# A change to a kernel

A Trainium2 kernel in Tile for eight cores. Each change is traced through the code before it is run; then its result is given, and at the end why.

## The inputs

From the reference program:

~~~python
kernel_name = 'mk_vit_tower_d1_tok_img768_r4_71fe2c'
~~~

The reference program's inputs, by name, type and shape, before any split over the cores:

~~~text
x: bfloat16 [16, 3, 128, 128]
L0_tok_patch_w: bfloat16 [192, 3, 16, 16]
L0_tok_patch_b: bfloat16 [192]
L0_tok_ln_g: bfloat16 [192]
L0_tok_ln_b: bfloat16 [192]
L0_tok_qkv_w: bfloat16 [192, 576]
L0_tok_qkv_b: bfloat16 [576]
L0_tok_proj_w: bfloat16 [192, 192]
L0_tok_proj_b: bfloat16 [192]
L0_tok_ff1_w: bfloat16 [192, 768]
L0_tok_ff1_b: bfloat16 [768]
L0_tok_ff2_w: bfloat16 [768, 192]
L0_tok_ff2_b: bfloat16 [192]
L0_attn_w_in: bfloat16 [576, 192]
L0_attn_w_out: bfloat16 [192, 192]
L0_ffn_w_fc: bfloat16 [768, 192]
L0_ffn_b_fc: bfloat16 [768]
L0_ffn_w_proj: bfloat16 [192, 768]
L0_ffn_b_proj: bfloat16 [192]
L0_ffn_alpha_e: bfloat16 [3]
L0_ffn_alpha_r: bfloat16 [3]
~~~

## The kernel

This version passes the check below.

~~~python
import numpy as np
from concourse import mybir
import concourse.bass as bass
F32 = mybir.dt.float32
BF = mybir.dt.bfloat16
F16 = mybir.dt.float16
I16 = mybir.dt.int16
ALU = mybir.AluOpType
ACT = mybir.ActivationFunctionType
AX = mybir.AxisListType
ET = mybir.EngineType
MAGIC = 12582912.0
O16 = 1536.0
D = 192
FF = 768
NLE = "natural_log_exp_and_others"
def input_shard_spec():
    return {"x": (("core_a", "core_b", "hbm"), None, None, None)}
def _tables():
    c = np.zeros((128, D + 6), np.float32)
    pos = np.arange(64, dtype=np.float32)[:, None]
    i = np.arange(D // 2, dtype=np.float32)[None, :]
    ang = pos / np.power(np.float32(10000.0), 2.0 * i / D)
    pe = np.zeros((64, D), np.float32)
    pe[:, 0::2] = np.sin(ang)
    pe[:, 1::2] = np.cos(ang)
    c[:64, :D] = pe
    c[64:, :D] = pe
    par = (np.arange(128) // 16) % 2
    o = D
    for q in range(2):
        m = (par == q).astype(np.float32)
        c[:, o + q] = m
        c[:, o + 2 + q] = -O16 * m
    c[:, o + 4] = 1e-5
    b = np.zeros((128, 32 + FF), np.float32)
    b[:64, 0:16] = 1.0
    b[64:, 16:32] = 1.0
    for j in range(3):
        for t in range(2):
            for p in range(2):
                u = 2 * j + t
                b[4 * j + 2 * t + p, 32 + u * 128 + p * 64 : 32 + u * 128 + p * 64 + 64] = -1.0
    m = np.zeros((128, D + FF), np.float32)
    h = np.arange(FF)
    e = np.arange(D)
    for base in (0, 32):
        for a, E in enumerate((96, 144, 192)):
            for k, R in enumerate((2, 3, 4)):
                r = base + a * 3 + k
                m[r, :D] = e < E
                m[r, D:] = h < R * E
    return c, b, m
def kernel(tc, ins, outs):
    nc = tc.nc
    with tc.manual_schedule(engines={ET.PE, ET.Activation, ET.DVE, ET.Pool}):
        _body(tc, nc, ins, outs[0])
def _body(tc, nc, ins, out):
    V, S, P, T, SY = nc.vector, nc.scalar, nc.gpsimd, nc.tensor, nc.sync
    cn, bn, mn = _tables()
    bfnp = mybir.dt.np(BF)
    ctab = nc.inline_tensor(cn, name="ctab")
    btab = nc.inline_tensor(bn.astype(bfnp), name="btab")
    mtab = nc.inline_tensor(mn.astype(bfnp), name="mtab")
    with (
        tc.sbuf_pool(name="w", bufs=1) as wp,
        tc.sbuf_pool(name="act", bufs=1) as ap,
        tc.psum_pool(name="psS", bufs=3) as psS,
        tc.psum_pool(name="psH", bufs=2) as psH,
        tc.psum_pool(name="psD", bufs=1) as psD,
        tc.psum_pool(name="psA", bufs=2) as psA,
    ):
        def sb(shape, dt, name):
            return ap.tile(list(shape), dt, name=name)
        def wt(shape, dt, name):
            return wp.tile(list(shape), dt, name=name)
        def pa(shape, dt=F32):
            return psA.tile(list(shape), dt, name="pa", tag="pa")
        def ph(shape=(128, 512), dt=F32):
            return psH.tile(list(shape), dt, name="hp", tag="hp")
        def pq():
            return [psS.tile([128, 512], F32, name="sp", tag="sp") for _ in range(3)]
        def ph2():
            ts = [ph(), ph()]
            return ts, (lambda u: ts[u // 3][:, (u % 3) * 128 : (u % 3) * 128 + 128])
        def flat(t_):
            return t_.rearrange("p a b -> p (a b)")
        def mm(o_, l, r, first, last=True):
            T.matmul(o_, lhsT=l, rhs=r, start=first, stop=last, skip_group_check=True)
        recvs = {}
        for k, n in (("c1", 2), ("cv", 2), ("c2", 3), ("c3", 1), ("c4", 2), ("c5", 2)):
            recvs[k] = sb([128, 32, n], F32, "recv_" + k)
        recv6 = sb([96, 8, 12], F32, "recv6")
        recv7 = sb([96, 8, 4], F32, "recv7")
        gath = [sb([128, 4, D], BF, f"gath{b}") for b in range(2)]
        X = wt([96, 8, 128], BF, "X")
        SY.dma_start(out=X[:], in_=ins["x"].rearrange("b c (g r) w -> (b c g) r w", r=8))
        idb = wt([128, 128], BF, "idb")
        pwn = [wt([96, FF], BF, f"pwn{t}") for t in range(2)]
        for t in range(2):
            (P if t else S).dma_start(out=pwn[t][:], in_=ins["L0_tok_patch_w"][t * 96 : t * 96 + 96].rearrange("p c h w -> p (c h w)"))
        S.preload_act_table_set(NLE)
        rows = wt([1, 2048], BF, "rows")
        pb = wt([128, D], BF, "pb")
        V.memset(pb[:], 0.0)
        P.dma_start(out=pb[0:1, :], in_=ins["L0_tok_patch_b"][:].unsqueeze(0))
        P.memset(idb[:], 1.0)
        P.affine_select(idb[:], idb[:], [[-1, 128]], ALU.is_equal, 0.0, base=0, channel_multiplier=1)
        prm = wt([96, 96], BF, "prm")
        for b in range(2):
            P.tensor_copy(prm[:].rearrange("p (c u b h) -> p b c u h", c=3, u=2, b=2)[:, b],
                          idb[0:96, 48 * b : 48 * b + 48].rearrange("p (c h u) -> p c u h", c=3, u=2))
        off = {}
        pos = 0
        def vec(pre, k):
            return ins["L0_" + pre + k][:].unsqueeze(0)
        def rowload(pre, k):
            nonlocal pos
            n = ins["L0_" + pre + k].shape[0]
            P.dma_start(out=rows[0:1, pos : pos + n], in_=vec(pre, k))
            off[k] = pos
            pos += n
        def row(k, a=0, n=None):
            return rows[0:1, off[k] + a : off[k] + a + n]
        def load(eng, src, shape, name, dt=BF):
            t_ = wt(shape, dt, name)
            eng.dma_start(out=t_[0 : src.shape[0]] if src.shape[0] != shape[0] else t_[:], in_=src)
            return t_
        def wsrc(key, pat, p):
            return ins[key].rearrange(pat, p=p)
        g_t = load(SY, ins["L0_tok_ln_g"][:].unsqueeze(0).to_broadcast([128, D]), [128, D], "g_t")
        lb_t = load(SY, ins["L0_tok_ln_b"][:].unsqueeze(0).to_broadcast([128, D]), [128, D], "lb_t")
        ct = load(SY, ctab[:], [128, cn.shape[1]], "ct", F32)
        ff1w = load(SY, wsrc("L0_tok_ff1_w", "(t p) f -> p t f", 96), [97, 2, FF], "ff1w")
        ff2w = load(SY, wsrc("L0_tok_ff2_w", "(t p) f -> p t f", 128), [128, 6, D], "ff2w")
        qkvw = load(SY, wsrc("L0_tok_qkv_w", "(t p) f -> p t f", 96), [97, 2, 3 * D], "qkvw")
        win = load(SY, wsrc("L0_attn_w_in", "(p t) f -> p t f", 96), [96, 6, D], "win")
        mt = load(SY, mtab[:], [128, mn.shape[1]], "mt")
        bt = load(SY, btab[:], [128, bn.shape[1]], "bt")
        wout = load(SY, wsrc("L0_attn_w_out", "(p t) f -> p t f", 96), [96, 2, D], "wout")
        projw = load(SY, wsrc("L0_tok_proj_w", "(t p) f -> p t f", 96), [97, 2, D], "projw")
        wfc = load(SY, wsrc("L0_ffn_w_fc", "(p t) f -> p t f", 128), [128, 6, D], "wfc")
        wpr = load(SY, wsrc("L0_ffn_w_proj", "(t p) f -> p t f", 96), [96, 2, FF], "wpr")
        P.dma_start(out=ff1w[96:97, 1, :], in_=vec("tok_", "ff1_b"))
        rowload("tok_", "ff2_b")
        P.dma_start(out=qkvw[96:97, 1, :], in_=vec("tok_", "qkv_b"))
        rowload("ffn_", "alpha_e")
        rowload("ffn_", "alpha_r")
        P.dma_start(out=projw[96:97, 1, :], in_=vec("tok_", "proj_b"))
        bfc = load(P, ins["L0_ffn_b_fc"].rearrange("(p t) -> p t", p=128), [128, 6], "bfc")
        rowload("ffn_", "b_proj")
        idf_t = wt([128, 128], F32, "idf")
        idf = idf_t[:]
        pe_t = ct[:, 0:D]
        o = D
        m01 = [ct[0:96, o + q : o + q + 1] for q in range(2)]
        mO = [ct[0:96, o + 2 + q : o + 3 + q] for q in range(2)]
        eps = ct[:, o + 4 : o + 5]
        oblk = bt[:, 0:32]
        dum = wt([128, 512], BF, "dum")
        V.memset(dum[:], 1.0)
        ones = wt([1, 128], BF, "ones")
        V.memset(ones[:], 1.0)
        vbd1 = sb([128, 2, D], BF, "vbd1")
        V.memset(vbd1[:], 0.0)
        vbd2 = sb([128, 2, D], BF, "vbd2")
        V.memset(vbd2[:], 0.0)
        cneg = wt([128, 128], F16, "cneg")
        V.memset(cneg[:], -O16)
        cneg_b = wt([128, 64], BF, "cneg_b")
        V.memset(cneg_b[:], -128.0)
        arow = wt([1, 128], F32, "arow")
        V.memset(arow[:], 0.0)
        one1 = wt([1, 1], F32, "one1")
        V.memset(one1[:], 1.0)
        ones64 = wt([128, 1], BF, "ones64")
        V.memset(ones64[:], 1.0)
        xt_tiles = {}
        for name in ("x0T", "yT", "c1T", "x1T", "zT", "z3T"):
            xt_tiles[name] = [sb([96, 128], BF, name + "0"), sb([97, 128], BF, name + "1")]
            if name != "zT":
                V.memset(xt_tiles[name][1][96:97, :], 1.0)
        nbig = wt([128, 1], F32, "nbig")
        V.memset(nbig[:], -1e30)
        mx = sb([128, 4], F32, "mx")
        V.memset(mx[:], 0.0)
        am4 = sb([128, 2], F32, "am4")
        V.memset(am4[:], 0.0)
        am5 = sb([128, 2], F32, "am5")
        V.memset(am5[:], 0.0)
        dps = psD.tile([128, 512], F32, name="dps")
        def warm(n, cols=512, after=None):
            if after is not None:
                T.matmul(dps[:, 0 : after.shape[1]], lhsT=idf[0 : after.shape[0]], rhs=after, start=True, stop=True, skip_group_check=True)
            for _ in range(n):
                T.matmul(dps[:, 0:cols], lhsT=dum[:, 0:128], rhs=dum[:, 0:cols], start=True, stop=True, skip_group_check=True)
        def copy_round(o_, src, scale, off_):
            S.activation(o_, src, ACT.Copy, bias=off_, scale=scale)
        def rstd_of(var, n, name):
            p = var.shape[0]
            ln_ = sb([p, n], F32, name + "_l")
            S.activation(ln_[:], var, ACT.Ln, bias=eps[0:p])
            rs = sb([p, n], F32, name + "_rs")
            S.activation(rs[:], ln_[:], ACT.Exp, scale=-0.5)
            return rs
        def ln_stats(src, name):
            st = sb([128, 6], F32, name + "_st")
            V.bn_stats(st[:], src)
            mv = sb([128, 2], F32, name + "_mv")
            V.bn_aggr(mv[:], st[:])
            return mv, rstd_of(mv[:, 1:2], 1, name)
        warm(5)
        pwT = [wt([128, 6, 96], BF, f"pwT{t}") for t in range(2)]
        XT = wt([128, 96, 8], BF, "XT")
        xp = pq()[0][:, 0:D]
        def pw_T(t, evac):
            tp = pa([128, 6, 96], BF)
            for k in range(6):
                T.transpose(tp[:, k, :], pwn[t][:, k * 128 : k * 128 + 128], idb[0:96, 0:96])
            evac(pwT[t][:], tp[:])
        Xw = X[:].rearrange("p r (w q) -> p w r q", q=16)
        Xp = []
        for i, (w0, nw, f) in enumerate(((0, 4, V.tensor_copy), (4, 2, S.copy), (6, 2, V.tensor_copy))):
            t_ = wt([96, nw, 8, 16], BF, f"Xp{i}")
            f(t_[:], Xw[:, w0 : w0 + nw])
            Xp += [t_[:, k].rearrange("p r q -> p (r q)") for k in range(nw)]
        for i in range(2):
            tp = ph([128, 4, 96])
            for w in range(4):
                mm(tp[:, w, :], Xp[4 * i + w], prm[:], w == 0)
            V.tensor_copy(XT[:, :, 4 * i : 4 * i + 4], tp[:].rearrange("p w n -> p n w"))
        pw_T(0, S.copy)
        pw_T(1, V.tensor_copy)
        mm(xp, dum[:, 0:128], pb[:], True, False)
        for t in range(2):
            for k in range(6):
                mm(xp[:, t * 96 : t * 96 + 96], XT[:, 16 * k : 16 * k + 16].rearrange("p n w -> p (n w)"), pwT[t][:, k, :], False, k == 5)
        bpe = wt([128, D], F32, "bpe")
        V.tensor_tensor(bpe[:], lb_t[:], pe_t, ALU.add)
        mv, rs = ln_stats(xp, "ln1")
        S.preload_act_table(ACT.Gelu_apprx_tanh)
        xg = sb([128, D], F32, "xg")
        V.scalar_tensor_tensor(xg[:], xp, mv[:, 0:1], g_t[:], ALU.subtract, ALU.mult)
        x0b = sb([128, D], BF, "x0b")
        V.scalar_tensor_tensor(x0b[:], xg[:], rs[:], bpe[:], ALU.mult, ALU.add)
        def evac2(src, name, split=True):
            o_ = xt_tiles[name]
            V.tensor_copy(o_[0][:], src[0][:])
            (S.copy if split else V.tensor_copy)(o_[1][0:96, :], src[1][:])
            return o_
        def transpose_bf(src, name, split=True):
            tp = [pa([96, 128], BF) for t in range(2)]
            for t in range(2):
                T.transpose(tp[t][:], src[:, t * 96 : t * 96 + 96], idb[:])
            return evac2(tp, name, split)
        def ff_hidden(xT, w1, name):
            ts, at = ph2()
            hT = sb([128, 6, 128], BF, name)
            for f in range(6):
                fs = slice(f * 128, f * 128 + 128)
                for kk in range(2):
                    mm(at(f), w1[0 : 96 + kk, kk, fs], xT[kk][:], f % 3 == 0 and kk == 0, kk == 1)
            for i in range(2):
                S.activation(flat(hT[:, 3 * i : 3 * i + 3, :]), ts[i][:, 0:384], ACT.Gelu_apprx_tanh)
            return hT
        V.tensor_copy(idf, idb[:])
        warm(6)
        x0T = transpose_bf(x0b, "x0T", False)
        warm(1)
        h0 = ff_hidden(x0T, ff1w, "h0")
        warm(1)
        S.preload_act_table_set(NLE)
        idh = wt([128, 128], F16, "idh")
        P.tensor_copy(idh[:], idb[:])
        cmx = ph
        def colmax(col, p, name):
            ps = cmx()[:, 0:128]
            T.transpose(ps[:, 0:p], col.to_broadcast([p, 128]), idf[0:p, 0:p])
            o_ = sb([128, 1], F32, name)
            jk = sb([128, p], F32, name + "_jk")
            V.tensor_scalar(jk[:], ps[:, 0:p], 1.0 / 127.0, 1e-8 / 127.0, ALU.mult, ALU.max, accum_out=o_[:])
            return o_
        ae = row("alpha_e", 0, 3).unsqueeze(2).to_broadcast([1, 3, 3])
        ar = row("alpha_r", 0, 3).unsqueeze(1).to_broadcast([1, 3, 3])
        wcol = [sb([96, 1], F32, f"wcol{i}") for i in range(2)]
        V.tensor_reduce(wcol[0][:], win[:], AX.XY, ALU.max, apply_absolute_value=True)
        for base in (0, 32):
            V.tensor_tensor(arow[:, base : base + 9].rearrange("p (a b) -> p a b", b=3), ae, ar, ALU.mult)
        yp = [pa([96, 128]) for t in range(2)]
        for t in range(2):
            mm(yp[t][:], row("ff2_b", t * 96, 96), ones[:], True, False)
        for f in range(6):
            if f == 3:
                swi = colmax(wcol[0][:], 96, "swi")
                iwi = sb([128, 1], F32, "iwi")
                V.reciprocal(iwi[:], swi[:])
                wq = sb([96, 6, D], F16, "wq")
                P.tensor_scalar(wq[:], win[:], iwi[0:96], O16, ALU.mult, ALU.add)
            for t in range(2):
                mm(yp[t][:], ff2w[:, f, t * 96 : t * 96 + 96], h0[:, f, :], False, f == 5)
        yT = evac2(yp, "yT", split=False)
        def headcols(w, t, par):
            return w[:, t, 2 * D : 3 * D].rearrange("p (h r d) -> p h r d", r=2, d=16)[:, :, par, :]
        def qkv_mms(xT, w, biased):
            qk = [ph([96, 2, 128]), ph([96, 2, 128])]
            vp = pa([128, 2, 96])
            kn = [96, 97 if biased else 96]
            for i in (1, 0):
                for t in range(2):
                    for kk in range(2):
                        mm(qk[i][:, t, :], w[0 : kn[kk], kk, i * D + t * 96 : i * D + t * 96 + 96], xT[kk][0 : kn[kk], :],
                           t == 0 and kk == 0, kk == 1)
            for par in range(2):
                for b in range(2):
                    for kk in range(2):
                        mm(vp[64 * par : 64 * par + 64, b, :], xT[kk][0 : kn[kk], b * 64 : b * 64 + 64],
                           headcols(w, kk, par)[0 : kn[kk]], b == 0 and kk == 0, kk == 1)
            return qk[0], qk[1], vp
        def scores(qT, kbd):
            sp = pq()
            for t in range(2):
                for b in range(2):
                    for j in range(3):
                        js = slice(32 * j, 32 * j + 32)
                        T.matmul(sp[j][64 * b : 64 * b + 64, t * 128 : t * 128 + 128], lhsT=qT[js, t, b * 64 : b * 64 + 64],
                                 rhs=kbd[js, t, b].rearrange("p r k -> p (r k)"), start=t == 0, stop=True, skip_group_check=True)
            return sp
        def av_j(cp, aT, vbd, j, first=True, last=True):
            for t in range(2):
                for b in range(2):
                    hp_ = 3 * t + j
                    T.matmul(cp[t][32 * j : 32 * j + 32, b * 64 : b * 64 + 64],
                             lhsT=vbd[:, b, hp_ * 32 : hp_ * 32 + 32],
                             rhs=aT(2 * j + t, b),
                             start=(first and b == 0), stop=last, skip_group_check=True)
        def av(cp, aT, vbd, first=True, last=True):
            for j in range(3):
                av_j(cp, aT, vbd, j, first, last)
        def vview(t_, par):
            return t_[64 * par : 64 * par + 64].rearrange("p b (h r d) -> p b h r d", r=2, d=16)[:, :, :, par, :]
        wqT = wt([96, 2, 3 * D], BF, "wqT")
        def wq_half(kk):
            tp = ph([96, 6, 96], F16)
            for t in range(6):
                T.transpose(tp[:, t, :], wq[:, t, kk * 96 : kk * 96 + 96], idh[0:96, 0:96])
            copy_round(wqT[:, kk, :].rearrange("p (e t) -> p t e", t=6), tp[:], 1.0, -O16)
        qp, kp, vp = qkv_mms(yT, qkvw, True)
        acp = pa([128, 1])
        mm(acp[:], arow[:], one1[:], True)
        kb1 = sb([96, 2, 2, 2, 64], BF, "kb1")
        kb1v = kb1[:].rearrange("p t b r k -> p (t b) r k")
        kv4 = kp[:].rearrange("p t (b k) -> p (t b) k", b=2)
        qT1 = sb([96, 2, 128], BF, "qT1")
        S.copy(qT1[:], qp[:])
        for par in range(2):
            V.tensor_scalar(kb1v[:, :, par, :], kv4, m01[par], None, ALU.mult)
        for par in range(2):
            S.copy(vview(vbd1, par), vp[64 * par : 64 * par + 64].rearrange("p b (h d) -> p b h d", d=16))
        wq_half(0)
        def transposed(sp, j):
            for t in range(2):
                for b in range(2):
                    js = slice(32 * j, 32 * j + 32)
                    c0 = 256 + t * 128 + b * 64
                    mm(sp[j][:, c0 : c0 + 64], kb1[js, t, b].rearrange("p r k -> p (r k)"), qT1[js, t, b * 64 : b * 64 + 64], False)
        sp1 = scores(qT1, kb1)
        transposed(sp1, 2)
        warm(1, 384)
        nm1 = sb([128, 12], BF, "nm1")
        for j in range(3):
            V.tensor_reduce(nm1[:, 4 * j : 4 * j + 4], sp1[j][:, 0:256].rearrange("p (u k) -> p u k", k=64), AX.X, ALU.max)
        transposed(sp1, 0)
        warm(1, 256)
        transposed(sp1, 1)
        nmp = pa([12, 128], BF)
        T.transpose(nmp[:], nm1[:], idb[:])
        warm(1, 256)
        nmT = sb([12, 128], BF, "nmT")
        V.tensor_copy(nmT[:], nmp[:])
        acol = wt([128, 1], F32, "acol")
        V.tensor_copy(acol[:], acp[:])
        for u in range(6):
            j, t = u // 2, u % 2
            mm(sp1[j][:, 256 + t * 128 : 384 + t * 128], bt[0:12, 32 + u * 128 : 160 + u * 128], nmT[:], False)
        flw = sb([128, 2], F32, "flw")
        V.tensor_scalar(flw[:], iwi[:].to_broadcast([128, 2]), 1e-8 / 127.0, None, ALU.mult)
        fk = sb([128, 1], F32, "fk")
        V.tensor_scalar(fk[:], iwi[:], iwi[:], 4e-8 / 127.0, ALU.mult, ALU.mult)
        sw2 = sb([128, 1], F32, "sw2")
        V.tensor_scalar(sw2[:], swi[:], swi[:], 0.25, ALU.mult, ALU.mult)
        flv = sb([128, 2], F32, "flv")
        V.memset(flv[:, 0:1], 1e-8 / 127.0)
        V.tensor_copy(flv[:, 1:2], flw[:, 0:1])
        warm(1, 384)
        aT1 = [sb([128, 2, 128], BF, f"aT1{i}") for i in range(3)]
        for i in range(3):
            S.activation(flat(aT1[i][:]), sp1[i][:, 256:512], ACT.Exp, scale=0.25)
        ahi = wt([128, 1], BF, "ahi")
        V.tensor_copy(ahi[:], acol[:])
        V.tensor_reduce(wcol[1][:], wout[:], AX.XY, ALU.max, apply_absolute_value=True)
        V.tensor_tensor(acol[32:64], acol[32:64], ahi[32:64], ALU.subtract)
        mo = wt([128, FF], BF, "mo")
        V.tensor_scalar(mo[:], mt[:, D:], acol[:], None, ALU.mult)
        dn1 = ph([96, 2, 128])
        cp1 = [pa([96, 128]) for t in range(2)]
        for j in range(3):
            for t in range(2):
                mm(dn1[32 * j : 32 * j + 32, t, :], oblk, aT1[j][:, t, :], t == 0)
            av_j(cp1, lambda u, b: aT1[u // 2][:, u % 2, b * 64 : b * 64 + 64], vbd1, j)
        rd1 = sb([96, 2, 128], F32, "rd1")
        S.activation(rd1[:], dn1[:], ACT.Ln)
        S.activation(rd1[:], rd1[:], ACT.Exp, scale=-1.0)
        S.preload_act_table(ACT.Gelu_apprx_tanh)
        x0 = sb([128, D], F32, "x0")
        V.scalar_tensor_tensor(x0[:], xg[:], rs[:], bpe[:], ALU.mult, ALU.add)
        w0m = wt([128, 6, D + 1], BF, "w0m")
        w1m = wt([96, 2, FF], BF, "w1m")
        mo6 = mo[:].rearrange("k (p t) -> k t p", t=6)
        def w0_mask(ps, g):
            for i in range(2):
                mm(ps[:, i * D : i * D + D], mo6[:, 2 * g + i, :], mt[:, 0:D], i == 0, True)
                mm(ps[:, 384 + i : 385 + i], mo6[:, 2 * g + i, :], ones64[:], False, True)
        def w0_mul(ps, g):
            gs = slice(2 * g, 2 * g + 2)
            V.tensor_tensor(w0m[:, gs, 0:D], wfc[:, gs, :], ps[:, 0:384].rearrange("p (a b) -> p a b", a=2), ALU.mult)
            V.tensor_tensor(w0m[:, gs, D], bfc[:, gs], ps[:, 384:386], ALU.mult)
        def w1_mask(ps, t, hh):
            mm(ps[0:96, 0:384], mt[:, t * 96 : t * 96 + 96], mo[:, hh * 384 : hh * 384 + 384], True)
        def w1_mul(ps, t, hh):
            hs = slice(hh * 384, hh * 384 + 384)
            V.tensor_tensor(w1m[:, t, hs], wpr[:, t, hs], ps[0:96, 0:384], ALU.mult)
        def w1_ev(ps, t, hh):
            hs = slice(hh * 384, hh * 384 + 384)
            msk = wt([96, 384], F32, f"msk{t}{hh}")
            S.copy(msk[:], ps[0:96, 0:384])
            P.tensor_tensor(w1m[:, t, hs], wpr[:, t, hs], msk[:], ALU.mult)
        w0T = wt([97, 2, FF], BF, "w0T")
        def w0_T(tp, t):
            n = 96 + t
            for f in range(6):
                T.transpose(tp[0:n, f, :], w0m[:, f, t * 96 : t * 96 + n], idb[:])
            S.copy(w0T[0:n, t, :].rearrange("p (e t) -> p t e", t=6), tp[0:n])
        w1T = wt([128, 6, D], BF, "w1T")
        def w1_T(tp, g):
            for f3 in range(3):
                f = g * 3 + f3
                for t in range(2):
                    T.transpose(tp[:, f3, t * 96 : t * 96 + 96], w1m[:, t, f * 128 : f * 128 + 128], idb[0:96, 0:96])
            S.copy(w1T[:, g * 3 : g * 3 + 3, :], tp[:])
        ps3 = pq()
        for g in range(3):
            w0_mask(ps3[g], g)
        warm(2)
        c1T = xt_tiles["c1T"]
        for t in range(2):
            V.tensor_tensor(c1T[t][0:96, :], cp1[t][:], rd1[:, t, :], ALU.mult)
        xt_ = [pa([96, 128]) for t in range(2)]
        for t in range(2):
            mm(xt_[t][:], idb[0:96, 0:96], x0T[t][0:96, :], True, False)
            for kk in range(2):
                mm(xt_[t][:], projw[0 : 96 + kk, kk, t * 96 : t * 96 + 96], c1T[kk][:], False, kk == 1)
        x1T = evac2(xt_, "x1T", split=False)
        warm(1)
        h1 = ff_hidden(x1T, ff1w, "h1")
        S.preload_act_table_set(NLE)
        x1p = pa([128, D])
        for kk in range(2):
            mm(x1p[:], c1T[kk][:], projw[0 : 96 + kk, kk, :], kk == 0, kk == 1)
        x1 = sb([128, D], F32, "x1")
        V.tensor_tensor(x1[:], x1p[:], x0[:], ALU.add)
        for g in range(2):
            w0_mul(ps3[g], g)
        x2p = pa([128, D])
        mm(x2p[:], ones[:], row("ff2_b", 0, D), True, False)
        for f in range(6):
            mm(x2p[:], h1[:, f, :], ff2w[:, f, :], False, f == 5)
        wq_half(1)
        x2 = sb([128, D], F32, "x2")
        V.tensor_tensor(x2[:], x2p[:], x1[:], ALU.add)
        b1s = wt([1, D], BF, "b1s")
        bufs = [r[:] for r in recvs.values()] + [recv6[:], recv7[:], gath[0][:], gath[1][:]]
        with tc.collective(replica_groups=[list(range(8))], shared_outs=bufs, sems=10) as cc:
            sems = list(cc.sems)
            def quad(cols, dst):
                n = dst.shape[1]
                V.tensor_reduce(dst, cols.unsqueeze(2).to_broadcast([128, n, 32]), AX.X, ALU.max, apply_transpose=True)
            def send(q, key):
                rv, n = recvs[key], q.shape[1]
                sem = sems.pop(0)
                src = q[0::32].unsqueeze(1).to_broadcast([4, 128, n])
                inc = cc.remote_dma_broadcast_einops(rv[:].rearrange("p (r a) n -> p r a n", a=4), src,
                                                     remote_sem=sem, repeat="R a p n -> S p R a n")
                g_ = sb([128, n if key in ("c1", "cv") else 1], F32, key + "_g")
                waited = []
                def recv(floor, cols=(0,)):
                    if not waited:
                        cc.wait_inc(sem, inc, acquire=[rv[:]])
                    waited.append(1)
                    for i in cols:
                        src = rv[:, :, i] if key in ("c1", "cv") else rv[:].rearrange("p x n -> p (x n)")
                        jk = sb([128, src.shape[1]], F32, f"{key}_jk{i}")
                        V.tensor_scalar(jk[:], src, 1.0 / 127.0, floor[:, i : i + 1], ALU.mult, ALU.max, accum_out=g_[:, i : i + 1])
                    return g_
                return recv
            def inv(g_, key):
                iv = sb([128, g_.shape[1]], F32, key + "_iv")
                V.reciprocal(iv[:], g_[:])
                return g_, iv
            def i16(t_):
                v = t_.bitcast(I16)
                if len(v.shape) == 2:
                    return v.rearrange("p (d z) -> p d z", z=2)[:, :, 0]
                return v.rearrange("p n (d z) -> p n d z", z=2)[:, :, :, 0]
            mv2, rs2 = ln_stats(x2[:], "ln2")
            w0_mul(ps3[2], 2)
            swo = colmax(wcol[1][:], 96, "swo")
            iwo = sb([128, 1], F32, "iwo")
            V.reciprocal(iwo[:], swo[:])
            ps3 = pq()
            for t in range(2):
                w1_mask(ps3[t], t, 0)
            warm(5)
            zb = sb([128, D], BF, "zb")
            V.tensor_scalar(zb[:], x2[:], mv2[:, 0:1], rs2[:], ALU.subtract, ALU.mult)
            zT = transpose_bf(zb, "zT")
            z = sb([128, D], F32, "z")
            V.tensor_scalar(z[:], x2[:], mv2[:, 0:1], rs2[:], ALU.subtract, ALU.mult)
            qp, kp, vp = qkv_mms(zT, wqT, False)
            V.tensor_reduce(mx[0:96, 1:2], kp[:], AX.XY, ALU.max, apply_absolute_value=True)
            V.tensor_reduce(mx[0:96, 0:1], qp[:], AX.XY, ALU.max, apply_absolute_value=True)
            q1 = sb([128, 2], F32, "q1")
            quad(mx[:, 0:2], q1[:])
            rcv = send(q1[:], "c1")
            w1_ev(ps3[0], 0, 0)
            w1_ev(ps3[1], 1, 0)
            V.tensor_reduce(mx[:, 3:4], vp[:], AX.XY, ALU.max, apply_absolute_value=True)
            V.tensor_reduce(mx[:, 2:3], z[:], AX.X, ALU.max, apply_absolute_value=True)
            qv = sb([128, 2], F32, "qv")
            quad(mx[:, 2:4], qv[:])
            rcvv = send(qv[:], "cv")
            wo = sb([96, 2, D], F16, "wo")
            copy_round(wo[:], wout[:], iwo[0:96], O16)
            woT = wt([96, 2, D], F16, "woT")
            tp = pa([96, 2, 2, 96], F16)
            for kk in range(2):
                for t in range(2):
                    T.transpose(tp[:, kk, t, :], wo[:, t, kk * 96 : kk * 96 + 96], idh[0:96, 0:96])
            warm(6)
            g1 = rcv(flw, (0, 1))
            i1 = sb([128, 2], F32, "i1")
            V.reciprocal(i1[:], g1[:])
            tq = sb([96, 2, 128], F16, "tq")
            copy_round(tq[:], qp[:], i1[0:96, 0:1], O16)
            tk = sb([96, 2, 128], F16, "tk")
            V.tensor_scalar(tk[:], kp[:], i1[0:96, 1:2], O16, ALU.mult, ALU.add)
            qb2 = sb([96, 2, 128], BF, "qb2")
            copy_round(qb2[:], tq[:], 1.0, -O16)
            gv = rcvv(flv, (1,))
            kb2 = sb([96, 2, 2, 2, 64], BF, "kb2")
            kb2v = kb2[:].rearrange("p t b r k -> p (t b) r k")
            tkv = tk[:].rearrange("p t (b k) -> p (t b) k", b=2)
            for par in range(2):
                V.tensor_scalar(kb2v[:, :, par, :], tkv, -O16, m01[par], ALU.add, ALU.mult)
            sp2 = scores(qb2, kb2)
            iv1 = sb([128, 2], F32, "iv1")
            V.reciprocal(iv1[:, 1:2], gv[:, 1:2])
            sqk = sb([128, 1], F32, "sqk")
            V.tensor_scalar(sqk[:], g1[:, 0:1], g1[:, 1:2], sw2[:], ALU.mult, ALU.mult)
            fl2 = sb([128, 1], F32, "fl2")
            V.tensor_scalar(fl2[:], i1[:, 0:1], i1[:, 1:2], fk[:], ALU.mult, ALU.mult)
            tv = sb([128, 2, 96], F16, "tv")
            copy_round(tv[:], vp[:], iv1[:, 1:2], O16)
            for par in range(2):
                copy_round(vview(vbd2, par), tv[64 * par : 64 * par + 64].rearrange("p b (h d) -> p b h d", d=16), 1.0, -O16)
            copy_round(woT[:].rearrange("p k (e t) -> p k t e", t=2), tp[:], 1.0, -O16)
            am = sb([128, 3], F32, "am")
            for j in range(3):
                V.tensor_reduce(am[:, j : j + 1], sp2[j][:, 0:256], AX.X, ALU.max, apply_absolute_value=True)
            q2 = sb([128, 3], F32, "q2")
            quad(am[:], q2[:])
            rcv = send(q2[:], "c2")
            nm2 = sb([128, 12], F32, "nm2")
            for j in range(3):
                V.tensor_reduce(nm2[:, 4 * j : 4 * j + 4], sp2[j][:, 0:256].rearrange("p (u k) -> p u k", k=64), AX.X, ALU.max, negate=True)
            w0_T(ph([97, 6, 128], BF), 0)
            warm(3)
            w0_T(ph([97, 6, 128], BF), 1)
            warm(4)
            g2, i2 = inv(rcv(fl2), "c2")
            cm = sb([128, 12], F32, "cm")
            V.tensor_scalar(cm[:], nm2[:], i2[:], MAGIC, ALU.mult, ALU.add)
            se = sb([128, 1], F32, "se")
            t2 = sb([128, 12, 64], F32, "t2")
            e2 = sb([128, 12, 64], F32, "e2")
            s2 = sb([128, 12], F32, "s2")
            for j in range(3):
                js = slice(4 * j, 4 * j + 4)
                V.scalar_tensor_tensor(t2[:, js, :], sp2[j][:, 0:256].rearrange("p (u k) -> p u k", k=64), i2[:],
                                       cm[:, js].unsqueeze(2).to_broadcast([128, 4, 64]), ALU.mult, ALU.add)
                if j == 0:
                    V.tensor_tensor(se[:], g2[:], sqk[:], ALU.mult)
                S.activation(e2[:, js, :], i16(t2[:, js, :]), ACT.Exp, scale=se[:])
            for j in range(3):
                js = slice(4 * j, 4 * j + 4)
                V.reduce_sum(s2[:, js], e2[:, js, :], axis=AX.X)
            am3 = sb([128, 1], F32, "am3")
            V.tensor_reduce(am3[:], s2[:], AX.X, ALU.min, negate=True)
            q3 = sb([128, 1], F32, "q3")
            quad(am3[:], q3[:])
            rcv = send(q3[:], "c3")
            r2 = sb([128, 12], F32, "r2")
            V.reciprocal(r2[:], s2[:])
            p2 = [sb([128, 4, 64], F16, f"p2{j}") for j in range(3)]
            warm(4, 512, cm[:])
            ps3 = pq()
            for t in range(2):
                w1_mask(ps3[t], t, 1)
            mm(ps3[2][0:1, 0:D], mo[:, 0:1], mt[:, 0:D], True)
            cp2 = [pa([96, 128]) for t in range(2)]
            av(cp2, lambda u, b: cneg_b[:, 0:64], vbd2, True, False)
            pTs = [ph([128, 512], F16), ph([128, 512], F16)]
            pT = lambda u: pTs[u // 3][:, (u % 3) * 128 : (u % 3) * 128 + 128]
            for j in (2, 0, 1):
                js = slice(4 * j, 4 * j + 4)
                (P if j == 2 else V).tensor_tensor(p2[j][:], e2[:, js, :], r2[:, js].unsqueeze(2).to_broadcast([128, 4, 64]), ALU.mult)
            for j in range(3):
                for t in range(2):
                    T.transpose(pT(2 * j + t), flat(p2[j][:, 2 * t : 2 * t + 2, :]), idh[:])
            warm(1)
            g3 = rcv(nbig)
            i3 = sb([128, 1], F32, "i3")
            V.tensor_scalar_mul(i3[:], g3[:], -127.0 * 127.0)
            aT2 = [sb([128, 3, 128], BF, f"aT2{i}") for i in range(2)]
            copy_round(flat(aT2[0][:]), pTs[0][:, 0:384], i3[:], 128.0)
            V.tensor_scalar(flat(aT2[1][:]), pTs[1][:, 0:384], i3[:], 128.0, ALU.mult, ALU.add)
            av(cp2, lambda u, b: aT2[u // 3][:, u % 3, b * 64 : b * 64 + 64], vbd2, False, True)
            for t in range(2):
                V.tensor_reduce(am4[0:96, t : t + 1], cp2[t][:], AX.X, ALU.max, apply_absolute_value=True)
            q4 = sb([128, 2], F32, "q4")
            quad(am4[:], q4[:])
            rcv = send(q4[:], "c4")
            rcvv(flv, (0,))
            V.reciprocal(iv1[:, 0:1], gv[:, 0:1])
            s4v = sb([128, 1], F32, "s4v")
            V.tensor_tensor(s4v[:], gv[:, 1:2], swi[:], ALU.mult)
            fv = sb([128, 1], F32, "fv")
            V.tensor_tensor(fv[:], iv1[:, 1:2], flw[:, 0:1], ALU.mult)
            sa = sb([128, 1], F32, "sa")
            V.reciprocal(sa[:], i3[:])
            sav = sb([128, 1], F32, "sav")
            V.tensor_tensor(sav[:], sa[:], s4v[:], ALU.mult)
            fl4 = sb([128, 1], F32, "fl4")
            V.tensor_tensor(fl4[:], fv[:], i3[:], ALU.mult)
            yq = [ph([96, 128]) for t in range(2)]
            for t in range(2):
                for kk in range(2):
                    mm(yq[t][:], woT[:, kk, t * 96 : t * 96 + 96], cneg[0:96, :], kk == 0, False)
            warm(6)
            g4, i4 = inv(rcv(fl4), "c4")
            cq = [sb([96, 128], F16, f"cq{t}") for t in range(2)]
            V.tensor_scalar(cq[0][:], cp2[0][:], i4[0:96], O16, ALU.mult, ALU.add)
            copy_round(cq[1][:], cp2[1][:], i4[0:96], O16)
            for kk in range(2):
                for t in range(2):
                    mm(yq[t][:], woT[:, kk, t * 96 : t * 96 + 96], cq[kk][:], False, kk == 1)
            scw = sb([128, 1], F32, "scw")
            V.scalar_tensor_tensor(scw[:], g4[:], sav[:], swo[:], ALU.mult, ALU.mult)
            fl5 = sb([128, 1], F32, "fl5")
            V.tensor_scalar(fl5[:], i4[:], fl4[:], iwo[:], ALU.mult, ALU.mult)
            zh = sb([128, D], F16, "zh")
            V.tensor_scalar(zh[:], z[:], iv1[:, 0:1], O16, ALU.mult, ALU.add)
            for t in range(2):
                V.tensor_reduce(am5[0:96, t : t + 1], yq[t][:], AX.X, ALU.max, apply_absolute_value=True)
            q5 = sb([128, 2], F32, "q5")
            quad(am5[:], q5[:])
            rcv = send(q5[:], "c5")
            zs = sb([96, 2, 128], F32, "zs")
            ztp = pa([96, 2, 128], F16)
            for t in range(2):
                T.transpose(ztp[:, t, :], zh[:, t * 96 : t * 96 + 96], idh[:])
            w1_T(pa([128, 3, D], BF), 0)
            warm(4)
            V.tensor_scalar(zs[:], ztp[:], -O16, gv[0:96, 0:1], ALU.add, ALU.mult)
            w1_mul(ps3[0], 0, 1)
            g5, i5 = inv(rcv(fl5), "c5")
            ty = [sb([96, 128], F32, f"ty{t}") for t in range(2)]
            sy = sb([128, 1], F32, "sy")
            V.tensor_tensor(sy[:], g5[:], scw[:], ALU.mult)
            V.tensor_scalar(ty[0][:], yq[0][:], i5[0:96], MAGIC, ALU.mult, ALU.add)
            copy_round(ty[1][:], yq[1][:], i5[0:96], MAGIC)
            warm(4, 512, ty[0][:, 0:8])
            r = sb([96, 2, 128], F32, "r")
            st6 = sb([96, 2, 6], F32, "st6")
            st7 = sb([96, 2, 2], F32, "st7")
            for t in range(2):
                V.scalar_tensor_tensor(r[:, t], i16(ty[t][:]), sy[0:96], zs[:, t], ALU.mult, ALU.add)
            for t in range(2):
                V.bn_stats(st6[:, t, :], r[:, t, :])
            sem6, sem7 = sems.pop(0), sems.pop(0)
            inc6 = cc.remote_dma_broadcast_einops(recv6[:], st6[:].rearrange("p t s -> p (t s)"), remote_sem=sem6, repeat="R p f -> S p R f")
            V.tensor_reduce(st7[:, :, 0], r[:], AX.X, ALU.max)
            V.tensor_reduce(st7[:, :, 1], r[:], AX.X, ALU.min, negate=True)
            inc7 = cc.remote_dma_broadcast_einops(recv7[:], st7[:].rearrange("p t s -> p (t s)"), remote_sem=sem7, repeat="R p f -> S p R f")
            w1_ev(ps3[1], 1, 1)
            warm(6, 512, st6[:].rearrange("p t s -> p (t s)"))
            cc.wait_inc(sem6, inc6, acquire=[recv6[:]])
            rv6 = recv6[:].rearrange("p r (t s) -> p r t s", s=6)
            mv6 = sb([96, 2, 2], F32, "mv6")
            for t in range(2):
                V.bn_aggr(mv6[:, t, :], rv6[:, :, t, :])
            rs6 = rstd_of(mv6[:, :, 1], 2, "rs6")
            smn = sb([96, 2, 2], F32, "smn")
            V.tensor_scalar(smn[:, :, 0], mv6[:, :, 0], -1.0, None, ALU.mult)
            V.tensor_copy(smn[:, :, 1], mv6[:, :, 0])
            cc.wait_inc(sem7, inc7, acquire=[recv7[:]])
            ext = sb([96, 2, 2], F32, "ext")
            V.tensor_reduce(ext[:], recv7[:].rearrange("p r (t s) -> p t s r", s=2), AX.X, ALU.max)
            dv = sb([96, 2, 2], F32, "dv")
            V.tensor_tensor(dv[:], ext[:], smn[:], ALU.add)
            dm = sb([96, 2, 2], F32, "dm")
            V.tensor_tensor(dm[:], dv[:], rs6[:].unsqueeze(2).to_broadcast([96, 2, 2]), ALU.mult)
            dx = sb([96, 1], F32, "dx")
            V.tensor_reduce(dx[:], dm[:], AX.XY, ALU.max)
            rn = [sb([96, 128], F32, f"rn{t}") for t in range(2)]
            for t in range(2):
                (P if t else V).tensor_scalar(rn[t][:], r[:, t], mv6[:, t, 0:1], rs6[:, t : t + 1], ALU.subtract, ALU.mult)
            s6 = colmax(dx[:], 96, "s6")
            i6 = sb([128, 1], F32, "i6")
            V.reciprocal(i6[:], s6[:])
            q6 = [sb([96, 128], F16, f"q6{t}") for t in range(2)]
            V.tensor_scalar(q6[0][:], rn[0][:], i6[0:96], O16, ALU.mult, ALU.add)
            copy_round(q6[1][:], rn[1][:], i6[0:96], O16)
            so6 = sb([128, 1], F32, "so6")
            S.mul(so6[:], s6[:], -O16)
            x2o = sb([128, D], F32, "x2o")
            S.activation(x2o[:], x2[:], ACT.Identity, bias=so6[:])
            warm(2)
            qtp = pa([128, D], F16)
            for t in range(2):
                T.transpose(qtp[:, t * 96 : t * 96 + 96], q6[t][:], idh[0:96, 0:96])
            x3 = sb([128, D], F32, "x3")
            V.scalar_tensor_tensor(x3[:], qtp[:], s6[:], x2o[:], ALU.mult, ALU.add)
            w1_T(pa([128, 3, D], BF), 1)
            mv3, rs3 = ln_stats(x3[:], "ln3")
            S.preload_act_table(ACT.Gelu_apprx_tanh)
            z3 = sb([128, D], BF, "z3")
            V.tensor_tensor(b1s[:], ps3[2][0:1, 0:D], row("b_proj", 0, D), ALU.mult)
            V.tensor_scalar(z3[:], x3[:], mv3[:, 0:1], rs3[:], ALU.subtract, ALU.mult)
            warm(4)
            z3T = transpose_bf(z3, "z3T", False)
            warm(1)
            h3 = ff_hidden(z3T, w0T, "h3")
            op = pa([128, D])
            mm(op[:], ones[:], b1s[:], True, False)
            for f in range(6):
                mm(op[:], h3[:, f, :], w1T[:, f, :], False, f == 5)
            ob = sb([128, D], BF, "ob")
            V.tensor_tensor(ob[:], op[:], x3[:], ALU.add)
            ov = out.rearrange("b s d -> (b s) d").rearrange("(r b i j) d -> r i b (j d)", r=8, b=2, j=4)
            for b in range(2):
                sem = sems.pop(0)
                inc = cc.remote_dma_broadcast_einops(gath[b][:], ob[64 * b : 64 * b + 64, :], remote_sem=sem,
                                                     repeat="R (i j) f -> S (R i) j f", sizes={"j": 4})
                cc.wait_inc(sem, inc, acquire=[gath[b][:]])
                (SY if b else S).dma_start(out=ov[:, :, b], in_=gath[b][:].rearrange("p j d -> p (j d)"))
~~~

## The check

Each version is built for the chip and then run in the instruction-level simulator with its race detector on. The run must end, and the outputs must be finite and agree with the reference within bounds. A version can fail by a data race, a semaphore race, a deadlock, NaN or inf, wrong values, a read of memory that it has not written, or a refusal by the build. The simulator fills memory that was never written with NaN and refuses most reads of bytes that still belong to an earlier tile. Tile gives a tile its slot at its first write; tiles of one tag take their slots in the order in which the code first writes them, while other ready work may be reordered; a deadlock over slots is found when the kernel is built.

## Change 1, to the kernel above

~~~diff
--- before.py
+++ after.py
@@ -357,31 +357,33 @@
         for par in range(2):
             S.copy(vview(vbd1, par), vp[64 * par : 64 * par + 64].rearrange("p b (h d) -> p b h d", d=16))
         wq_half(0)
-        def transposed(sp, j):
+        warm(1, 256)
+        def transposed(j):
             for t in range(2):
                 for b in range(2):
                     js = slice(32 * j, 32 * j + 32)
-                    c0 = 256 + t * 128 + b * 64
-                    mm(sp[j][:, c0 : c0 + 64], kb1[js, t, b].rearrange("p r k -> p (r k)"), qT1[js, t, b * 64 : b * 64 + 64], False)
+                    c0 = t * 128 + b * 64
+                    mm(sT[j][:, c0 : c0 + 64], kb1[js, t, b].rearrange("p r k -> p (r k)"), qT1[js, t, b * 64 : b * 64 + 64],
+                       j == 0 and t == 0 and b == 0)
         sp1 = scores(qT1, kb1)
-        transposed(sp1, 2)
-        warm(1, 384)
+        st_ = ph()
+        sT = [st_[:, 0:256], st_[:, 256:512], sp1[2][:, 256:512]]
+        for j in range(3):
+            transposed(j)
+        warm(3)
         nm1 = sb([128, 12], BF, "nm1")
         for j in range(3):
             V.tensor_reduce(nm1[:, 4 * j : 4 * j + 4], sp1[j][:, 0:256].rearrange("p (u k) -> p u k", k=64), AX.X, ALU.max)
-        transposed(sp1, 0)
-        warm(1, 256)
-        transposed(sp1, 1)
         nmp = pa([12, 128], BF)
         T.transpose(nmp[:], nm1[:], idb[:])
-        warm(1, 256)
+        warm(1, 384)
         nmT = sb([12, 128], BF, "nmT")
         V.tensor_copy(nmT[:], nmp[:])
         acol = wt([128, 1], F32, "acol")
         V.tensor_copy(acol[:], acp[:])
         for u in range(6):
             j, t = u // 2, u % 2
-            mm(sp1[j][:, 256 + t * 128 : 384 + t * 128], bt[0:12, 32 + u * 128 : 160 + u * 128], nmT[:], False)
+            mm(sT[j][:, t * 128 : 128 + t * 128], bt[0:12, 32 + u * 128 : 160 + u * 128], nmT[:], False)
         flw = sb([128, 2], F32, "flw")
         V.tensor_scalar(flw[:], iwi[:].to_broadcast([128, 2]), 1e-8 / 127.0, None, ALU.mult)
         fk = sb([128, 1], F32, "fk")
@@ -394,7 +396,7 @@
         warm(1, 384)
         aT1 = [sb([128, 2, 128], BF, f"aT1{i}") for i in range(3)]
         for i in range(3):
-            S.activation(flat(aT1[i][:]), sp1[i][:, 256:512], ACT.Exp, scale=0.25)
+            S.activation(flat(aT1[i][:]), sT[i], ACT.Exp, scale=0.25)
         ahi = wt([128, 1], BF, "ahi")
         V.tensor_copy(ahi[:], acol[:])
         V.tensor_reduce(wcol[1][:], wout[:], AX.XY, ALU.max, apply_absolute_value=True)
@@ -618,6 +620,7 @@
             mm(ps3[2][0:1, 0:D], mo[:, 0:1], mt[:, 0:D], True)
             cp2 = [pa([96, 128]) for t in range(2)]
             av(cp2, lambda u, b: cneg_b[:, 0:64], vbd2, True, False)
+            warm(4)
             pTs = [ph([128, 512], F16), ph([128, 512], F16)]
             pT = lambda u: pTs[u // 3][:, (u % 3) * 128 : (u % 3) * 128 + 128]
             for j in (2, 0, 1):
@@ -655,7 +658,7 @@
             for t in range(2):
                 for kk in range(2):
                     mm(yq[t][:], woT[:, kk, t * 96 : t * 96 + 96], cneg[0:96, :], kk == 0, False)
-            warm(6)
+            warm(5)
             g4, i4 = inv(rcv(fl4), "c4")
             cq = [sb([96, 128], F16, f"cq{t}") for t in range(2)]
             V.tensor_scalar(cq[0][:], cp2[0][:], i4[0:96], O16, ALU.mult, ALU.add)
~~~

### Trace

1. The hunks, in the diff's order.
 - (a) `warm(1, 256)` is added after `wq_half(0)`. It touches bank `dps`.
 - (b) `transposed(j)` now writes `sT[j]` at `c0 = t * 128 + b * 64`. Its start flag is `j == 0 and t == 0 and b == 0`.
 - (c) `st_ = ph()` is a new tile of tag `hp` (2 slots). `sT` is `st_[:, 0:256]`, `st_[:, 256:512]` and `sp1[2][:, 256:512]`. All three `transposed` calls now run before the reduces, followed by `warm(3)`.
 - (d) The calls for j = 0 and 1 between the reduces and `nmp` go, with their warm. The later warm becomes 384 columns.
 - (e) The mask matmuls and the `Exp` activations use `sT`.
 - (f) `warm(4)` is added before `pTs`, and `warm(6)` becomes `warm(5)` before `g4`.

2. Warm changes. `warm` without `after` reads only `dum`, set by `V.memset(dum[:], 1.0)`, and writes only `dps[:, 0:cols]` with `start=True`. `dps` is a bank of its own that nothing reads. 256, 384 and 512 fp32 columns all fit 2 KiB. These edits change only timing on the PE queue and close here.

3. Names and shapes. `transposed` uses `sT` as a closure name, and `sT = [...]` runs before the loop that calls it. For j=1, t=1, b=1, `c0` is 192, so the output is `st_[:, 448:512]`, the last columns of the bank. The last call, j=2, t=1, b=1, reaches `sp1[2][:, 448:512]`. The mask matmul writes 128 columns at `t * 128`. `sT[i]` is [128, 256], as is `flat(aT1[i][:])`. No index leaves its tile.

4. Slots of `hp`: can the extra tile block the two-slot ring?
 - The order of first writes is kp (since `for i in (1, 0)`), qp, the `wq_half(0)` tile, `st_`, then `dn1`.
 - The `wq_half` tile and `st_` need kp and qp freed. The last readers are the two `V.tensor_scalar(kb1v...)` and `S.copy(qT1[:], qp[:])`. Both come before anything that needs `st_`.
 - `dn1` needs the `wq_half` tile freed by its `copy_round` on ScalarE, which stands ahead of the `Exp` activations.
 - `ff_hidden` for `h1` then needs `st_` freed by those activations and `dn1` freed by `S.activation(rd1[:], dn1[:], ACT.Ln)`. Both precede it.
 
 Every release stands ahead of its waiter, so there is no cycle.

5. Written bits in `st_`: is a single start for two halves enough?
 - The first matmul has lhsT `kb1[0:32, 0, 0]` flattened to 128 columns, so its output covers 128 partitions by 64 columns.
 - The Trainium skill's PSUM page says that a first matmul clears the bits over the whole 2 KiB bank on the quadrants it writes. Here that is all four quadrants.
 - The remaining j=0 matmuls, at columns 64, 128 and 192, find their bits clear and overwrite. So do the j=1 matmuls at 256 to 448.
 - The mask matmuls with `nmT` then add, as intended.
 
 Values and flags are right.

6. Written bits in `sp1[2]`. `scores` starts at t=0 for b=0 (partitions 0–63) and b=1 (64–127), and t=1 has no start. All quadrants are cleared, and columns 256:512 stay clear until `transposed(2)` overwrites them. This closes.

7. Which part of the PE array writes each bank? `js = slice(32 * j, 32 * j + 32)` selects the operands' partitions, and K is 32. The row tile is therefore row 0 for j=0, row 32 for j=1 and row 64 for j=2.
 - In `scores`, row tile j writes only `sp[j]`, one bank per row tile. The earlier `transposed(sp, j)` kept that pairing.
 - Now `sT[0]` and `sT[1]` are halves of one 2 KiB bank, `st_`. The sequence on the PE is four matmuls from row tile 0 into columns 0–255, then at once four from row tile 32 into columns 256–511.
 - Does anything separate the fourth (j=0, t=1, b=1, columns 192:256) from the fifth (j=1, t=0, b=0, columns 256:320)? Nothing does: no instruction stands between them, both operands `kb1` and `qT1` are already complete, and no other engine takes part.

8. Does queue order on TensorE suffice there? The Trainium skill's TensorE page says that MATMULs in different row groups run concurrently, starting about 4 ns apart, though they start and end in program order. A 64-column matmul lasts longer than that, so the fourth and fifth overlap. The PSUM page says that different row tiles may not access one PSUM bank at the same time. It measures a collision for two TensorE writes from different row tiles of one tiling mode into one bank × quadrant, disjoint columns being no protection.
 
 Both matmuls here are K=32 by M=128, the same tiling mode, and both write all four quadrants. Automatic dependency tracking gives two TensorE instructions queue order only, which does not cover this case. Suspicion confirmed: an unordered PSUM bank conflict.

9. Do the mask matmuls add another conflict? Their lhsT is `bt[0:12, ...]`, in row tile 0, and they write `st_` after row tile 32 did. They read `nmT`, copied from `nmp`, whose transpose follows every `transposed` call on the PE. Matmuls complete in program order, so the wait on VectorE's copy puts them after those writes. `sp1[2]` is covered the same way.

10. Other engines on these banks. The `tensor_reduce` over `sp1[2][:, 0:256]` follows `transposed(2)` in the same bank, and the `Exp` reads of `st_` follow the mask matmuls. PE against VectorE or ScalarE in one bank is serialized through tracked dependencies. These close.

11. Hunk (f) leaves the accumulation in `cp2` untouched: the `cneg_b` pass starts it, and the `aT2` pass continues it in those banks. `yq` likewise keeps its start at `kk == 0`.

12. Weighing. Slots, bits, shapes and the cross-engine reads hold. One fault remains: row tiles 0 and 32 writing bank `st_` back to back with no wait, which lies on the straight path of every schedule. The remaining doubt is whether the race detector models row-tile overlap inside TensorE. The forecast is a data race in the form of a PSUM bank conflict, between `transposed(0)` and `transposed(1)`.

Verdict before the run: it fails with a data race (chance of passing: 17 in 100).

### Result

The version failed with a data race.

~~~text
concourse.bass_interp.WorkerRaceCondition: Worker process crashed during simulation: 1 (exit code 1), 2 (exit code 1), 3 (exit code 1), 4 (exit code 1), 5 (exit code 1), 6 (exit code 1), 7 (exit code 1), 8 (exit code 1)
Worker 1 raised bass_rust.PsumBankConflict: PSUM bank conflict (core 0): PE WRITE(hp_414) and the earlier PE WRITE(hp_414) both use PSUM bank 4, partitions 0-31, and nothing orders them: the earlier instruction is PE instruction #228 and engine PE is only synchronized with PE instructions through #165. PSUM collision: two Tensor Engine matmuls from different row tiles (stationary operands at SBUF partitions 0 and 32, tiling mode 32x128) write the same PSUM bank quadrant (partitions 0-127 and 0-127) without ordering. The PE array runs different row tiles of one tiling mode concurrently; on trn2 [cut]
Prior Instruction I-418 :  PE Matmult out=[dt.float32@hp_414_set+192:[[512, 128], [1, 64]]] in=[dt.bfloat16@qT1_384_set+192:[[256, 32], [1, 64]], dt.bfloat16@kb1_383_set+384:[[512, 32], [1, 128]]] start_tensor_calc=False stop_tensor_calc=True tile_size=(32, 128) tile_position=(0, 0) ldweights=False  layer=timed_kernel
Current Instruction I-419 :  PE Matmult out=[dt.float32@hp_414_set+256:[[512, 128], [1, 64]]] in=[dt.bfloat16@qT1_384_set+8192:[[256, 32], [1, 64]], dt.bfloat16@kb1_383_set+16384:[[512, 32], [1, 128]]] start_tensor_calc=False stop_tensor_calc=True tile_size=(32, 128) tile_position=(32, 0) ldweights=False  layer=timed_kernel
Prior Instruction Traceback:
File "kernel.py", line 57, in kernel
_body(tc, nc, ins, outs[0])
File "kernel.py", line 372, in _body
transposed(j)
File "kernel.py", line 366, in transposed
mm(sT[j][:, c0 : c0 + 64], kb1[js, t, b].rearrange("p r k -> p (r k)"), qT1[js, t, b * 64 : b * 64 + 64],
~~~

## Trying a fix

Steps 7 and 8 found it: I-418 is row tile 0 ending `st_` at +192, I-419 row tile 32 starting at +256, both in PSUM bank 4. The message is cut after the row-tile text. Row tile 32 needs another bank; `sp1[1]` already belongs to it.

~~~diff
--- before.py
+++ after.py
@@ -368,5 +368,5 @@
         sp1 = scores(qT1, kb1)
         st_ = ph()
-        sT = [st_[:, 0:256], st_[:, 256:512], sp1[2][:, 256:512]]
+        sT = [st_[:, 0:256], sp1[1][:, 256:512], sp1[2][:, 256:512]]
         for j in range(3):
             transposed(j)
~~~

Each bank now takes `transposed` writes from one row tile, and the mask matmuls still follow the wait on `nmT`. `scores` clears the written bits of `sp1[1]` in all quadrants, so columns 256:512 are overwritten first without a start, as in `sp1[2]`. The reduce of `sp1[1]` now follows `transposed(1)`, which waits for no reduce, so no cycle arises. Slots stay as traced in step 4. What remains is a fault hidden behind the first, which looks unlikely. Chance of passing: 93 in 100.

The patched version passed the check.

The pass confirms that a separate bank for j=1 ends the conflict and that no second fault was hidden behind it in the simulator; the patched version was not run on a chip. The patch cures the fault and adds no wait on TensorE. It gives up the packing of j=1 into `st_`, whose columns 256:512 now stay unused, and the reduce over `sp1[1]` now has to follow `transposed(1)` in that bank.

## Why change 1 failed

The rule that decides the case stands on the Trainium skill's PSUM page and in the message: different row tiles of one tiling mode must not write one bank quadrant unordered, and TensorE queue order is not enough. Before the change, each `transposed(sp, j)` wrote its own `sp[j]`, the bank that row tile j alone had written in `scores`, so these products kept one row tile per bank.

The fault is real on the chip: the skill page measured error 1004 for such pairs at four or more fp32 columns per matmul, and these write 64.

The trace in hindsight. Steps 7 and 8 decided it, and both name the pair that the check reported. Step 12's doubt, whether the detector models row-tile overlap inside TensorE, is settled: it does. Step 4's slot order held in both runs, since neither build met a deadlock. The failing run did not reach step 9's mask matmuls. The patched version passed with them: they write `sp1[1]` and `sp1[2]` from row tile 0 after row tiles 32 and 64 did, behind the wait on `nmT`. Step 8's words on disjoint columns go beyond the page's row-tile measurement, which does not say whether the columns overlapped; the message reports the conflict at disjoint columns.

To carry over. When outputs of row-tiled matmuls are repacked into shared PSUM tiles, list for each bank the start partitions of the stationary operands that write it; writes of two different row tiles of one tiling mode to one bank quadrant that only queue order separates need a cure, for example a wait, an explicit drain or separate banks, even at disjoint columns.
